# Two centred buffers and a new order of the Vector work in the first layer-norm pass, with the second pass's Pool work also reordered

A Trainium2 kernel in raw Bass, reviewed for correctness before it was run.

## The reference

~~~python
import numpy as np
import jax
import jax.numpy as jnp
def _softmax(x, axis=-1):
    return jax.nn.softmax(x, axis=axis)
def _gelu(x):
    return jax.nn.gelu(x, approximate=True)
def _silu(x):
    return jax.nn.silu(x)
def _sigmoid(x):
    return jax.nn.sigmoid(x)
def _layernorm(x, axis=-1, eps=1e-05):
    m = jnp.mean(x, axis=axis, keepdims=True)
    v = jnp.var(x, axis=axis, keepdims=True)
    return (x - m) / jnp.sqrt(v + eps)
def _scatter_add(tgt, idx, src, axis=0):
    return tgt.at[idx].add(src)
def _segment_sum(src, seg, n):
    return jax.ops.segment_sum(src, seg, n)
kernel_name = 'mk_gnn_preln_d2_gnn_r32_7553ad'
def setup_inputs(seed: int=0):
    np.random.seed(seed)
    _w = jnp.asarray
    def _rec_inputs():
        import jax
        import jax.numpy as jnp
        _gk = jax.random.key(seed)
        x = -0.0005121 + 1.001 * jax.random.normal(jax.random.fold_in(_gk, 1), (50000, 64), jnp.float32)
        src = jax.random.randint(jax.random.fold_in(_gk, 2), (50000,), 0, 50000, jnp.int32)
        dst = jnp.minimum((50000 * jax.random.uniform(jax.random.fold_in(_gk, 3), (50000,)) ** 2.0).astype(jnp.int32), 49999)
        _o = jnp.argsort(dst, stable=True)
        src = src[_o]
        dst = dst[_o]
        edge_type_32 = jax.random.randint(jax.random.fold_in(_gk, 13), (50000,), 0, 32, jnp.int32)
        return (x, src, dst, edge_type_32)
    x, src, dst, edge_type_32 = _rec_inputs()
    def _L0_gnn_setup():
        import jax, jax.numpy as jnp
        import numpy as np
        N, E, D = (50000, 25000, 64)
        key = jax.random.key(seed)
        ks = jax.random.split(key, 8)
        s = 1.0 / np.sqrt(2 * D)
        inp = {'node_emb': jax.random.normal(ks[0], (N, D), dtype=jnp.float32), 'edge_index': jax.random.randint(ks[1], (2, E), 0, N, dtype=jnp.int64), 'W1': jax.random.normal(ks[2], (2 * D, D), dtype=jnp.float32) * s, 'b1': jnp.zeros((D,), dtype=jnp.float32), 'W2': jax.random.normal(ks[3], (D, D), dtype=jnp.float32) * (1.0 / np.sqrt(D)), 'b2': jnp.zeros((D,), dtype=jnp.float32), 'Wg': jax.random.normal(ks[4], (D, D), dtype=jnp.float32) * (1.0 / np.sqrt(D)), 'bg': jnp.zeros((D,), dtype=jnp.float32)}
        return inp
    _L0_gnn_all = _L0_gnn_setup()
    _L0_gnn_in = {k: v for k, v in _L0_gnn_all.items() if k in ('W1', 'b1', 'W2', 'b2', 'Wg', 'bg')}
    del _L0_gnn_all
    def _L1_gnn_setup():
        import jax, jax.numpy as jnp
        import numpy as np
        N_NODES = 3125
        N_EDGES = 50000
        IN_FEAT = 64
        OUT_FEAT = 64
        NUM_RELS = 32
        NUM_BASES = 8
        key = jax.random.key(seed)
        k = jax.random.split(key, 8)
        feat = jax.random.normal(k[0], (N_NODES, IN_FEAT), dtype=jnp.float32)
        coeff = jax.random.normal(k[1], (NUM_RELS, NUM_BASES), dtype=jnp.float32) * (1.0 / np.sqrt(NUM_RELS))
        W = jax.random.normal(k[2], (NUM_BASES, IN_FEAT, OUT_FEAT), dtype=jnp.float32) * (1.0 / np.sqrt(IN_FEAT))
        h_bias = jnp.zeros((OUT_FEAT,), dtype=jnp.float32)
        loop_weight = jax.random.normal(k[3], (IN_FEAT, OUT_FEAT), dtype=jnp.float32) * (1.0 / np.sqrt(IN_FEAT))
        src = jax.random.randint(k[4], (N_EDGES,), 0, N_NODES, dtype=jnp.int64)
        dst = jnp.sort(jax.random.randint(k[5], (N_EDGES,), 0, N_NODES, dtype=jnp.int64))
        etypes = jax.random.randint(k[6], (N_EDGES,), 0, NUM_RELS, dtype=jnp.int64)
        return {'feat': feat, 'coeff': coeff, 'W': W, 'h_bias': h_bias, 'loop_weight': loop_weight, 'src': src, 'dst': dst, 'etypes': etypes}
    _L1_gnn_all = _L1_gnn_setup()
    _L1_gnn_in = {k: v for k, v in _L1_gnn_all.items() if k in ('coeff', 'W', 'h_bias', 'loop_weight')}
    del _L1_gnn_all
    return {'x': x, 'src': src, 'dst': dst, 'edge_type_32': edge_type_32, 'L0_gnn_W1': _L0_gnn_in['W1'], 'L0_gnn_b1': _L0_gnn_in['b1'], 'L0_gnn_W2': _L0_gnn_in['W2'], 'L0_gnn_b2': _L0_gnn_in['b2'], 'L0_gnn_Wg': _L0_gnn_in['Wg'], 'L0_gnn_bg': _L0_gnn_in['bg'], 'L1_gnn_coeff': _L1_gnn_in['coeff'], 'L1_gnn_W': _L1_gnn_in['W'], 'L1_gnn_h_bias': _L1_gnn_in['h_bias'], 'L1_gnn_loop_weight': _L1_gnn_in['loop_weight']}
def reference(x, src, dst, edge_type_32, L0_gnn_W1, L0_gnn_b1, L0_gnn_W2, L0_gnn_b2, L0_gnn_Wg, L0_gnn_bg, L1_gnn_coeff, L1_gnn_W, L1_gnn_h_bias, L1_gnn_loop_weight):
    import jax
    import jax.numpy as jnp
    def _L0_gnn_ref(node_emb, edge_index, W1, b1, W2, b2, Wg, bg):
        import jax, jax.numpy as jnp
        import numpy as np
        src, dst = (edge_index[0], edge_index[1])
        pair_emb = jnp.concatenate([node_emb[src], node_emb[dst]], axis=-1)
        h = jax.nn.relu(pair_emb @ W1 + b1)
        interaction = h @ W2 + b2
        gate = jax.nn.sigmoid(interaction @ Wg + bg)
        gated = interaction * gate
        N = node_emb.shape[0]
        summed = jax.ops.segment_sum(gated, src, num_segments=N)
        counts = jax.ops.segment_sum(jnp.ones((src.shape[0],), dtype=gated.dtype), src, num_segments=N)
        pooled = summed / jnp.maximum(counts, 1.0)[:, None]
        return pooled
    def _L1_gnn_ref(feat, coeff, W, h_bias, loop_weight, src, dst, etypes):
        import jax, jax.numpy as jnp
        import numpy as np
        N_NODES = 3125
        N_EDGES = 50000
        IN_FEAT = 64
        OUT_FEAT = 64
        NUM_RELS = 32
        NUM_BASES = 8
        N, F = feat.shape
        R, B = coeff.shape
        O = W.shape[-1]
        seg = dst * R + etypes
        msgs = feat[src]
        agg_rel = jax.ops.segment_sum(msgs, seg, num_segments=N * R)
        agg_rel = agg_rel.reshape(N, R, F)
        agg = jnp.einsum('nrf,rb->nbf', agg_rel, coeff).reshape(N, B * F)
        h = agg @ W.reshape(B * F, O)
        h = h + h_bias
        h = h + feat @ loop_weight
        return jax.nn.relu(h)
    edge_index = jnp.stack([src, dst])
    h = jnp.maximum(_layernorm(x, axis=-1), 0.0)
    x = x + _L0_gnn_ref(h, edge_index, L0_gnn_W1, L0_gnn_b1, L0_gnn_W2, L0_gnn_b2, L0_gnn_Wg, L0_gnn_bg)
    h = jnp.maximum(_layernorm(x, axis=-1), 0.0)
    x = x + _L1_gnn_ref(h, L1_gnn_coeff, L1_gnn_W, L1_gnn_h_bias, L1_gnn_loop_weight, src, dst, edge_type_32)
    return x
_drawn_inputs = setup_inputs
def setup_inputs(seed=0):
    import zlib
    import numpy as np
    out = dict(_drawn_inputs(seed))
    spreads = {'L0_gnn_b1': (0.0, 0.285),
     'L0_gnn_b2': (0.0, 0.1),
     'L0_gnn_bg': (0.0, 0.8),
     'L1_gnn_h_bias': (0.0, 0.1)}
    factors = {}
    for name, (base, spread) in spreads.items():
        noise = np.random.default_rng([zlib.crc32(name.encode()), seed]).standard_normal(out[name].shape)
        drawn = base * np.exp(spread * noise) if base else spread * noise
        out[name] = jnp.asarray(drawn.astype(out[name].dtype))
    for name, factor in factors.items():
        out[name] = (out[name] * factor).astype(out[name].dtype)
    return out
~~~

## The kernel before

This version passed the check below.

Parts that the change does not touch are left out, as marked.

~~~python
from contextlib import ExitStack
import concourse.bass as bass
from concourse import mybir
ALU = mybir.AluOpType
ACT = mybir.ActivationFunctionType
AX = mybir.AxisListType
F32 = mybir.dt.float32
F16 = mybir.dt.float16
BF16 = mybir.dt.bfloat16
I32 = mybir.dt.int32
ds = bass.ds
N = 50000
E = 50000
D = 64
RELS, BASES = 32, 8
P = 128
R = 4
GN = P * R
NG = -(-N // GN)
LASTP = (N - (NG - 1) * GN) // R
EP, ET = 125, 400
TG = 4
SG = ET // TG
NT = NG * TG
ES = NT // TG
STEPS = ES + NG - 1
PB = 4
W = D + 1
EPS = 1e-5
NB = NG // 2
BT = 2 * R
assert EP * ET == E and NT * P >= E and ES == NG and NB * 2 == NG and (N - (NG - 1) * GN) % R == 0
def gnn_kernel(nc, x, src, dst, etype, w1, b1, w2, b2, wg, bg, coeff, wb, hbias, loopw, out):
    with ExitStack() as ctx:
        def sb(name, shape, dt=F32):
            return ctx.enter_context(nc.sbuf_tensor(name, shape, dt))
        def ps(name, dt=F32, cols=512):
            return ctx.enter_context(nc.psum_tensor(name, [P, cols], dt))
        def sem(name):
            return ctx.enter_context(nc.semaphore(name))
        h_dram = nc.dram_tensor("h_rows", [N, D], F32)
        h1_dram = nc.dram_tensor("h1_rows", [N, 4 * D], BF16)
        x1_dram = nc.dram_tensor("x1_rows", [N, D], F32)
        T = sb("node_table", [P, NG, R, W])
# ... lines 45 to 226 left out
        PAIRS = (NB - 1) // 2
# ... lines 228 to 235 left out
        def over_turns(eng, body, last):
# ... lines 237 to 241 left out
            for c in range(2 * PAIRS - 2, last + 1):
                body(c, c % 2, c // 2)
        def within(c):
            return not isinstance(c, int) or 0 <= c < NB
        def name_of(c):
# ... lines 247 to 255 left out
        def has(s, ahead):
            return not isinstance(s, int) or s + ahead < ES
        def wait(eng, signal, value):
            if not isinstance(value, int) or value > 0:
                eng.wait_ge(signal, value)
        def moved(q, uses):
            return (uses + 1) * 16 if q is not None else uses * 16 + 32
        def moved_pass(b):
# ... lines 264 to 267 left out
        def done(ins):
            nc.vector.wait_ge(vdone, begun(ins))
        def begun(ins):
            ins.then_inc(vdone, 1)
            own[1] += 1
            return own[0] + own[1]
# ... lines 274 to 281 left out
        def _(sp):
# ... lines 283 to 299 left out
            for b in range(2):
                load(x, b, b)
            def first(c, b, uses):
                if within(c + 2):
                    sp.wait_ge(centred, c + 1)
                    load(x, c + 2, b)
                if within(c - 1):
                    sp.wait_ge(hb_ready[1 - b], uses + b)
                    block_dma(sp, h_dram, hb[1 - b], name_of(c - 1), False, hb_stored[1 - b])
            over_turns(sp, first, NB)
            sp.wait_ge(centred, NB)
            for b in range(2):
                load(x, b, b)
            def second(c, b, uses):
                if within(c):
                    sp.wait_ge(x1_ready, c + 1)
                    if within(c + 2):
                        load(x, c + 2, b)
                    block_dma(sp, x1_dram, x1b[b], name_of(c), False, x1_stored[b])
                if within(c - 2):
                    sp.wait_ge(hi16_twice, c - 1)
                    sp.wait_ge(lo16_ready, c - 1)
                    block_dma(sp, h1_dram, h16[b], name_of(c - 2), False, h16_stored[b])
            over_turns(sp, second, NB + 1)
            for b in range(2):
                sp.wait_ge(x1_stored[b], moved_pass(b))
            def load_x1(q, b, uses):
                wait(sp, out_ready[b], uses)
                block_dma(sp, x1_dram, xb[b], q, True, x_loaded[b])
            over_blocks(sp, load_x1)
        @block.gpsimd
        def _(pool):
            nc.gpsimd.iota(iota512[:, :], [[1, R], [R, P]], base=0, channel_multiplier=0,
                           allow_small_or_imprecise_dtypes=True).then_inc(consts, 1)
            nc.gpsimd.iota(iota16[:, :], [[1, NT]], base=0, channel_multiplier=0,
                           allow_small_or_imprecise_dtypes=True).then_inc(consts, 1)
            nc.gpsimd.iota(rel3[:, :], [[0, 3], [1, RELS]], base=0, channel_multiplier=0,
                           allow_small_or_imprecise_dtypes=True).then_inc(consts, 1)
            nc.gpsimd.iota(group_base[:, :], [[GN, NG]], base=0, channel_multiplier=0,
                           allow_small_or_imprecise_dtypes=True).then_inc(consts, 1)
            nc.gpsimd.iota(ones32[:, :], [[1, P]], base=0, channel_multiplier=-1,
                           allow_small_or_imprecise_dtypes=True).then_inc(consts, 1)
            def scale_lo(s):
                with pool.Fori(0, ET // PB) as i:
                    for b in range(PB):
                        t = i * PB + b
                        pool.wait_ge(eq_ready, s * ET + t + 1)
                        nc.gpsimd.tensor_tensor(lo_hot[b][:, 2, :], eq_hot[b][:, :],
                                                part[2][:, ds(t, 1)].broadcast_to([EP, P]),
                                                ALU.mult).then_inc(pool_scaled, 1)
            scale_lo(0)
            scale_lo(1)
            def gather(layer, table, buf, s, b, i):
                pool.wait_ge(idx_ready[b], layer * (ES // 2) + i + 1)
                if not isinstance(s, int) or s >= 2:
                    pool.wait_ge(rows_turned, layer * ES + s - 1)
                pool.sem_inc(gathers_started, 1)
                for u in range(TG):
                    for e, dest in enumerate(buf(b, u)):
                        pool.indirect_dma_start(
                            out=dest, out_offset=None, in_=table[:, :],
                            in_offset=bass.IndirectOffsetOnAxis(ap=idx[b][:, e, u:u + 1], axis=0)
                        ).then_inc(gathered[b], 16)
            for b in range(2):
                pool.wait_ge(hb_stored[b], moved_pass(b))
            over_sets(pool, lambda s, b, i: gather(
                0, h_dram, lambda b, u: (rows[b][:, u, 0, :], rows[b][:, u, 1, :]), s, b, i))
            def mean_of_messages(c, b):
                pool.wait_ge(counts_inverted, c + 1)
                wait(pool, x1_ready, c)
                nc.gpsimd.tensor_tensor(
                    pooled, block_of(T, c)[:, :, 0:D],
                    st[b][:, 6, :].rearrange("p (t o) -> p t o", o=1).broadcast_to([P, BT, D]),
                    ALU.mult).then_inc(pooled_ready, 1)
            def second(c, b, uses):
                o = 1 - b
                if within(c - 1):
                    pool.wait_ge(hi16_ready, c)
                    wait(pool, lo16_ready, c - 1)
                    nc.gpsimd.tensor_tensor(hrest[:, :, :], hb[o][:, :, :], h16[o][:, :, 0:D],
                                            ALU.subtract).then_inc(rest16_ready, 1)
                if within(c + 1):
                    mean_of_messages(c + 1, o)
                if within(c - 1):
                    pool.wait_ge(rest16_ready, c)
                    pool.wait_ge(mid16_ready, c)
                    nc.gpsimd.tensor_tensor(h16[o][:, :, 2 * D:3 * D], hrest[:, :, :], h16[o][:, :, D:2 * D],
                                            ALU.subtract).then_inc(lo16_ready, 1)
            pool.wait_ge(rows_turned, ES)
            mean_of_messages(0, 0)
            over_turns(pool, second, NB)
            for b in range(2):
                pool.wait_ge(h16_stored[b], moved_pass(b))
            def fold(s):
                pool.wait_ge(weighed_ready, s * TG + TG)
                nc.gpsimd.tensor_tensor(half[:, :, :, :].rearrange("p u b f -> p u (b f)"),
                                        weighed[:, :, 0:4, :].rearrange("p u b f -> p u (b f)"),
                                        weighed[:, :, 4:8, :].rearrange("p u b f -> p u (b f)"),
                                        ALU.add).then_inc(half_ready, 1)
                pool.wait_ge(half_ready, s + 1)
                nc.gpsimd.tensor_tensor(quarter[:, :, :, :].rearrange("p u b f -> p u (b f)"),
                                        half[:, :, 0:2, :].rearrange("p u b f -> p u (b f)"),
                                        half[:, :, 2:4, :].rearrange("p u b f -> p u (b f)"),
                                        ALU.add).then_inc(quarter_ready, 1)
                pool.wait_ge(quarter_ready, s + 1)
                if not isinstance(s, int) or s >= 1:
                    pool.wait_ge(msg_ready, ES + s)
                nc.gpsimd.tensor_tensor(msum[:, :, :], quarter[:, :, 0, :], quarter[:, :, 1, :],
                                        ALU.add).then_inc(msum_ready, 1)
            def gather_and_fold(s, b, i):
                if isinstance(s, int) and s < 2:
                    return
                gather(1, h1_dram, lambda b, u: (rows16[b][:, u, :],), s, b, i)
                fold(s - 2)
            for s in range(2):
                gather(1, h1_dram, lambda b, u: (rows16[b][:, u, :],), s, s, 0)
            over_sets(pool, gather_and_fold)
            fold(ES - 2)
            fold(ES - 1)
            def store_out(q, b, uses):
                pool.wait_ge(out_ready[b], uses + 1)
                block_dma(pool, out, hb[b], q, False, out_stored[b])
            over_blocks(pool, store_out)
            for b in range(2):
                pool.wait_ge(out_stored[b], moved_pass(b))
        @block.scalar
        def _(act):
            act.wait_ge(w2_turned, 1)
            nc.scalar.activation(w2T[:, :], p_tr[0:D, 0:D + 1], ACT.Copy).then_inc(w2_copied, 1)
            act.wait_ge(wprep, 3)
            def norm(base):
                def body(c, b, uses):
                    o = 1 - b
                    if within(c - 1):
                        act.wait_ge(var_ready, base + c)
                        nc.scalar.activation(st[o][:, 3, :], st[o][:, 2, :], ACT.Sqrt, bias=eps[:, 0:1],
                                             scale=1.0 / D).then_inc(dev_ready, 1)
                    if base and within(c - 2):
                        act.wait_ge(looped, c - 1)
                        nc.scalar.activation(block_of(T, c - 2)[:, :, 0:D],
                                             p_out[:, :].rearrange("p (t f) -> p t f", f=D), ACT.Copy).then_inc(loop_added, 1)
                    if base and within(c - 1):
                        act.wait_ge(hb_ready[o], PAIRS + 1 - o + uses + b)
                        nc.scalar.activation(h16[o][:, :, 0:D], hb[o][:, :, :], ACT.Copy).then_inc(hi16_ready, 1)
                    if within(c):
                        act.wait_ge(centred, base + c + 1)
                        nc.scalar.activation(sq[:, :, :], cen[:, :, :], ACT.Square).then_inc(squared, 1)
                    if base and within(c - 1):
                        act.wait_ge(h1_turned, c)
                        nc.scalar.activation(hbT[:, :], p_tr[:, :], ACT.Copy).then_inc(h1_copied, 1)
                        act.wait_ge(rest16_ready, c)
                        nc.scalar.activation(h16[o][:, :, D:2 * D], hrest[:, :, :], ACT.Copy).then_inc(mid16_ready, 1)
                return body
            over_turns(act, norm(0), NB)
            def scale_lo(s):
                with act.Fori(0, ET // PB) as i:
                    for b in range(PB):
                        t = i * PB + b
                        act.wait_ge(eq_ready, s * ET + t + 1)
                        for c in range(2):
                            m = nc.scalar.activation(lo_hot[b][:, c, :], eq_hot[b][:, :], ACT.Copy,
                                                     scale=part[c][:, ds(t, 1)])
                        m.then_inc(act_scaled, 1)
            scale_lo(0)
            scale_lo(1)
            def parts(layer, s, b):
                n = layer * ES + s
                act.wait_ge(msum_ready, n + 1)
                nc.scalar.activation(msg_hi[b][:, :, 0:D], msum[:, :, :], ACT.Copy).then_inc(hi_ready, 1)
                act.wait_ge(rest_ready, n + 1)
                nc.scalar.activation(msg_mid[b][:, :, :], mrest[:, :, :], ACT.Copy).then_inc(mid_ready, 1)
            def copy_turned(s):
                act.wait_ge(rows_turned, s + 1)
                nc.scalar.activation(rowsT[:, :], p_tr[:, :], ACT.Copy).then_inc(turned_copied, 1)
            def hidden(s):
                act.wait_ge(hid_ready, s + 1)
                nc.scalar.activation(hidT[0:D, :], p_mm[0:D, :], ACT.Relu, bias=b1s[:, 0:1]).then_inc(hidT_ready, 1)
            def gates(s):
                act.wait_ge(pre_ready, s + 1)
                nc.scalar.activation(gate[:, :, :], p_out[:, :].rearrange("p (u e f) -> p u e f", u=TG, e=2)[:, :, 1, :],
                                     ACT.Tanh, scale=0.5).then_inc(gate_ready, 1)
            def layer0(s, b, i):
                if has(s, 1):
# ... lines 483 to 513 left out
        def _(pe):
# ... lines 515 to 520 left out
            def zero(bank, cols):
                return mm(bank[:, 0:cols], zero16[0:EP, 0:P], zero16[0:EP, 0:cols], start=True, stop=False,
                          skip_group_check=True)
            def add(out_, lhsT, rhs):
                return mm(out_, lhsT, rhs, start=False, stop=False, skip_group_check=True)
            run = (p_run, p_tr)
            def source_keys(t):
                return lambda u: kept_hot[:, ds(t * (TG * NG) + u * NG, NG)], kept_hot[:, ds(t * (TG * NG), TG * NG)]
            def destination_keys(b):
                return lambda u: key_hot[b][:, u * NG:(u + 1) * NG], key_hot[b][:, :]
            def over_unsorted(body):
                for b in range(2):
# ... lines 533 to 579 left out
            def move(s):
# ... lines 581 to 584 left out
                with pe.Fori(0, ET // PB) as i:
                    for b in range(PB):
# ... lines 587 to 593 left out
                        pe.wait_ge(pool_scaled, n + 1)
                        add(pk[2][:, 0:NT], lo_hot[b][:, 2, :], hi_hot[b][:, :]).then_inc(place_used, 1)
            move(0)
            move(1)
# ... lines 598 to 616 left out
            def turn0(s, b, i):
                pe.wait_ge(gathered[b], 2 * 16 * TG * (i + 1))
                wait(pe, turned_copied, s)
                for u in range(TG):
                    m = nc.tensor.transpose(p_tr[:, u * P:(u + 1) * P],
# ... lines 622 to 626 left out
            def outputs(s):
                pe.wait_ge(hidT_ready, s + 1)
                wait(pe, msum_ready, s)
                for u in range(TG):
                    m = mm(p_out[:, u * P:(u + 1) * P], hidT[:, u * P:(u + 1) * P], w2s[:, :],
# ... lines 632 to 645 left out
            over_sets(pe, layer0)
            def loop_block(q, b, uses):
                c = uses * 2 + b if q is not None else NB - 1
                pe.wait_ge(hb_ready[b], (PAIRS + 1 - b) + uses + 1)
                wait(pe, h1_copied, c)
                for j in range(4):
                    m = nc.tensor.transpose(p_tr[:, j * P:(j + 1) * P],
                                            hb[b][:, 2 * j:2 * j + 2, :].rearrange("p t f -> p (t f)"), ident[:, :])
                m.then_inc(h1_turned, 1)
                pe.wait_ge(h1_copied, c + 1)
                wait(pe, loop_added, c)
                for k in range(3):
                    mm(p_out[:, :], onesb[0:1, :], hbias3[k][0:1, :].rearrange("p (o f) -> p o f", o=1).broadcast_to([1, BT, D]),
# ... lines 659 to 664 left out
            def turn1(s, b, i):
                pe.wait_ge(rel_ready, s + 1)
                wait(pe, relT_ready, s)
                for u in range(TG):
                    m = nc.tensor.transpose(p_rel[0:3 * RELS, u * P:(u + 1) * P], rel_hot[:, u, :], ident16[:, :])
# ... lines 670 to 676 left out
                pe.wait_ge(relT_ready, s + 1)
                wait(pe, cof_ready, s)
                for u in range(TG):
                    m = mm(p_out[:, u * BASES:(u + 1) * BASES], rel_hotT[:, u * P:(u + 1) * P], cpart[:, :],
                           start=(u == 0), stop=(u == TG - 1), skip_group_check=True)
                m.then_inc(cof_made, 1)
            def edges(s):
                pe.wait_ge(turned_copied, ES + s + 1)
                for u in range(TG):
                    wait(pe, weighed_ready, (s - 1) * TG + u + 1)
                    for n, (h, k) in enumerate(((0, 0), (0, 1), (1, 2))):
                        m = mm(pk[u][:, :], rows16T[:, u, h, :], wparts[k][:, :, :].rearrange("p b f -> p (b f)"),
# ... lines 689 to 701 left out
        def _(dve):
            v = nc.vector
            dve.wait_ge(consts, 5)
            v.tensor_scalar(tri[:, :], ones32[:, :], 0.0, None, ALU.is_gt).then_inc(vdone, 1)
            v.tensor_scalar(trc[:, :], ones32[:, :], 0.0, None, ALU.is_le).then_inc(vdone, 1)
            v.tensor_scalar(ident[:, :], ones32[:, :], 0.0, None, ALU.is_equal).then_inc(vdone, 1)
            v.tensor_scalar(ident16[:, :], ones32[:, :], 0.0, None, ALU.is_equal).then_inc(vdone, 1)
            dve.wait_ge(vdone, 4)
            own[1] = 4
            v.tensor_copy(identb[:, :], ident[:, :])
# ... lines 712 to 724 left out
            dve.wait_ge(w2_folded, 1)
            v.tensor_scalar(w2s[:, 0:D], w2s[:, 0:D], 0.5, None, ALU.mult)
            v.tensor_tensor(w2s[:, D:2 * D], p_mm[0:D + 1, 0:D], bgs[:, :], ALU.add).then_inc(weights_ready, 1)
            done(v.tensor_copy(c3b[0][:, :], c3[:, :]))
            done(v.tensor_tensor(c3r[:, :], c3[:, :], c3b[0][:, :], ALU.subtract))
            done(v.tensor_copy(c3b[1][:, :], c3r[:, :]))
            done(v.tensor_tensor(c3[:, :], c3r[:, :], c3b[1][:, :], ALU.subtract))
            done(v.tensor_copy(c3b[2][:, :], c3[:, :]))
            for k in range(3):
                done(v.tensor_copy(cpart[k * RELS:(k + 1) * RELS, :], c3b[k][k * RELS:(k + 1) * RELS, :]))
            done(v.tensor_copy(hbias3[0][:, :], hbias_s[:, :]))
            done(v.tensor_tensor(hbias_r[:, :], hbias_s[:, :], hbias3[0][:, :], ALU.subtract))
            done(v.tensor_copy(hbias3[1][:, :], hbias_r[:, :]))
            done(v.tensor_tensor(hbias3[2][:, :], hbias_r[:, :], hbias3[1][:, :], ALU.subtract))
            done(v.tensor_copy(wparts[0][:, :, :], wcat[:, :, :]))
            done(v.tensor_tensor(wcat_r[:, :, :], wcat[:, :, :], wparts[0][:, :, :], ALU.subtract))
            done(v.tensor_copy(wparts[1][:, :, :], wcat_r[:, :, :]))
            done(v.tensor_tensor(wparts[2][:, :, :], wcat_r[:, :, :], wparts[1][:, :, :], ALU.subtract))
            done(v.tensor_copy(wparts[2][0:D, :, :], wparts[0][0:D, :, :]))
            dve.wait_ge(loaded_edges, 48)
            done(v.tensor_scalar(e_tmp[:, :], e_src[:, :], 5, None, ALU.arith_shift_right))
            done(v.tensor_copy(part[0][:, :], e_tmp[:, :]))
            done(v.tensor_scalar(e_tmp[:, :], e_src[:, :], 31, 5, ALU.bitwise_and, ALU.logical_shift_left))
            done(v.tensor_scalar(e_tm2[:, :], e_dst[:, :], 11, None, ALU.arith_shift_right))
            done(v.tensor_tensor(e_tm3[:, :], e_tmp[:, :], e_tm2[:, :], ALU.bitwise_or))
            done(v.tensor_copy(part[1][:, :], e_tm3[:, :]))
            done(v.tensor_scalar(e_tmp[:, :], e_dst[:, :], 2047, None, ALU.bitwise_and))
            done(v.tensor_scalar(part[2][:, :], e_tmp[:, :], 1.0, None, ALU.add))
            done(v.tensor_copy(part[3][:, :], e_typ[:, :]))
            for k, e in enumerate((e_src, e_dst)):
                done(v.tensor_scalar(e_tmp[:, :], e[:, :], 9, None, ALU.arith_shift_right))
                done(v.tensor_copy(key[k][:, :], e_tmp[:, :]))
            def invert_counts(c, b):
                done(v.tensor_scalar(st[b][:, 5, :], block_of(T, c)[:, :, D:W].rearrange("p t w -> p (t w)"), 1.0, None, ALU.max))
                v.reciprocal(st[b][:, 6, :], st[b][:, 5, :]).then_inc(counts_inverted, 1)
            def norms(second):
                base = NB if second else 0
                X = x1b if second else xb
                def body(c, b, uses):
                    o = 1 - b
                    if within(c):
                        dve.wait_ge(x_loaded[b], moved(name_of(c), uses) + (moved_pass(b) if second else 0))
                        if second:
                            wait(dve, x1_stored[b], uses * 16)
                            dve.wait_ge(pooled_ready, c + 1)
                            v.tensor_tensor(x1b[b][:, :, :], xb[b][:, :, :], pooled, ALU.add).then_inc(x1_ready, 1)
                    if within(c - 1):
                        dve.wait_ge(squared, base + c)
                        v.tensor_reduce(st[o][:, 2, :], sq[:, :, :], AX.X, ALU.add).then_inc(var_ready, 1)
                    if within(c):
                        if second:
                            dve.wait_ge(x1_ready, c + 1)
                        done(v.tensor_reduce(st[b][:, 0, :], X[b][:, :, :], AX.X, ALU.add))
                        mean = begun(v.tensor_scalar(st[b][:, 1, :], st[b][:, 0, :], 1.0 / D, None, ALU.mult))
                    if within(c - 1):
                        dve.wait_ge(dev_ready, base + c)
                        inverse = begun(v.reciprocal(st[o][:, 4, :], st[o][:, 3, :]))
                        used = uses - 1 + b
                        wait(dve, h16_stored[o] if second else hb_stored[o], used * 16)
                        if second and within(c - 3):
                            dve.wait_ge(h1_turned, c - 2)
                        dve.wait_ge(vdone, inverse)
                        v.scalar_tensor_tensor(
                            out=hb[o][:, :, :], in0=cen[:, :, :], scalar=0.0,
                            in1=st[o][:, 4, :].rearrange("p (t o) -> p t o", o=1).broadcast_to([P, BT, D]),
                            op0=ALU.max, op1=ALU.mult).then_inc(hb_ready[o], 1)
                    if second and within(c + 1):
                        invert_counts(c + 1, o)
                    if within(c):
                        dve.wait_ge(vdone, mean)
                        if within(c - 1):
                            dve.wait_ge(hb_ready[o], (PAIRS + 1 - o if second else 0) + uses + b)
                        v.tensor_tensor(cen[:, :, :], X[b][:, :, :],
                                        st[b][:, 1, :].rearrange("p (t o) -> p t o", o=1).broadcast_to([P, BT, D]),
                                        ALU.subtract).then_inc(centred, 1)
                    if second and within(c - 1):
                        dve.wait_ge(hb_ready[o], PAIRS + 1 - o + uses + b)
                        v.tensor_copy(h16[o][:, :, 3 * D:4 * D], hb[o][:, :, :]).then_inc(hi16_twice, 1)
                per = 4 if second else 3
                for c in range(4):
                    body(c, c % 2, c // 2)
                loop_starts()
                with dve.Fori(2, PAIRS - 1) as i:
                    for b in range(2):
                        turn((i - 2) * 2 + b, per)
                        body(i * 2 + b, b, i)
                loop_ends(2 * PAIRS - 6, per)
                for c in range(2 * PAIRS - 2, NB + 1):
                    body(c, c % 2, c // 2)
            norms(False)
            for b in range(2):
                dve.wait_ge(hb_stored[b], moved_pass(b))
            def over_unsorted(body):
                for b in range(2):
                    body(b, b)
                with dve.Fori(1, SG // 2) as i:
                    for b in range(2):
                        body(i * 2 + b, b)
            def source_hots(t):
                for u in range(TG):
                    m = v.tensor_scalar(kept_hot[:, ds(t * (TG * NG) + u * NG, NG)], iota16[0:EP, 0:NG],
                                        key[0][:, ds(t * TG + u, 1)], None, ALU.is_equal)
                m.then_inc(kept_ready, 1)
            def destination_hots(t, b, i):
                dve.wait_ge(key_used[b], i)
                for u in range(TG):
                    m = v.tensor_scalar(key_hot[b][:, u * NG:(u + 1) * NG], iota16[0:EP, 0:NG],
                                        key[1][:, ds(t * TG + u, 1)], None, ALU.is_equal)
                m.then_inc(key_ready, 1)
            for b in range(2):
# ... lines 835 to 842 left out
            for s in range(2):
                dve.wait_ge(counted, s + 1)
                done(v.tensor_copy(totals[:, :], (p_run, p_tr)[s][:, 0:NG]))
                done(v.tensor_tensor_scan(starts[:, :], ones32[:, 0:NG], totals[:, :], 0.0, ALU.mult, ALU.add))
                v.tensor_tensor(starts[:, :], starts[:, :], totals[:, :], ALU.subtract).then_inc(starts_ready, 1)
            def places(s, t, hots):
                dve.wait_ge(ranks_ready[s], t + 1)
                if not isinstance(t, int) or t > 0:
                    dve.wait_ge(ranks_read[s], t)
                for u in range(TG):
                    m = v.scalar_tensor_tensor(out=junk[:, s * TG + u, :], in0=(p_run, p_tr)[s][0:EP, u * NG:(u + 1) * NG],
                                               scalar=1.0, in1=hots(u), op0=ALU.mult, op1=ALU.mult,
                                               accum_out=pos_f[s][:, ds(t * TG + u, 1)])
                m.then_inc(ranks_read[s], 1)
            def ranked(t, b, i):
                destination_hots(t, b, SG // 2 + i + 1)
                if not isinstance(t, int) or t > 0:
                    places(1, t - 1, lambda u: key_hot[1 - b][:, u * NG:(u + 1) * NG])
                places(0, t, lambda u: kept_hot[:, ds(t * (TG * NG) + u * NG, NG)])
# ... lines 862 to 868 left out
            def sort(s):
                dve.wait_ge(ranks_read[s], SG)
                done(v.tensor_copy(e_tmp[:, :], pos_f[s][:, :]))
                done(v.tensor_scalar(e_tm2[:, :], e_tmp[:, :], 7, None, ALU.arith_shift_right))
                done(v.tensor_scalar(e_tm3[:, :], e_tmp[:, :], P - 1, None, ALU.bitwise_and))
                done(v.tensor_copy(place_hi[:, :], e_tm2[:, :]))
                done(v.tensor_copy(place_lo[:, :], e_tm3[:, :]))
                with dve.Fori(0, ET // PB) as i:
                    for b in range(PB):
                        t = i * PB + b
                        dve.wait_ge(place_used, s * ET + t + 1)
                        v.tensor_scalar(eq_hot[b][:, :], iota16[0:EP, 0:P], place_lo[:, ds(t, 1)], None,
                                        ALU.is_equal).then_inc(eq_ready, 1)
                        m = v.tensor_scalar(hi_hot[b][:, :], iota16[0:EP, :], place_hi[:, ds(t, 1)], None, ALU.is_equal)
                        if s:
                            m = v.tensor_scalar(lo_hot[b][:, 3, :], iota16[0:EP, 0:P], place_lo[:, ds(t, 1)],
                                                part[3][:, ds(t, 1)], ALU.is_equal, ALU.mult)
                        m.then_inc(place_ready, 1)
                dve.wait_ge(place_used, (s + 1) * ET + PB)
                done(v.tensor_copy(dec_i[0][:, :], pk[1][:, 0:NT]))
                done(v.tensor_scalar(dec_i[1][:, :], dec_i[0][:, :], 5, None, ALU.arith_shift_right))
                done(v.tensor_copy(dec[0][:, :], dec_i[1][:, :]))
                done(v.scalar_tensor_tensor(out=dec[1][:, :], in0=pk[0][:, 0:NT], scalar=32.0, in1=dec[0][:, :],
# ... lines 892 to 909 left out
                done(v.tensor_scalar(dec[0][:, :], pk[2][:, 0:NT], 0.0, -65536.0, ALU.is_equal, ALU.mult))
                v.tensor_tensor(node[s][:, :], seg[:, :], dec[0][:, :], ALU.add).then_inc(pieces_read, 1)
                dve.wait_ge(pieces_read, s + 1)
            def put_idx(layer, s, b):
# ... lines 914 to 924 left out
            def steps(layer, s):
                g0 = dve.value_load(first_group[layer][0:1, ds(s, 1)], min_val=0, max_val=NG - 1)
                g1 = dve.value_load(first_group[layer][0:1, ds(s + 1, 1)], min_val=0, max_val=NG - 1)
                with dve.Fori(g0, g1 + 1) as g:
                    k = s + g + layer * STEPS
                    for u in range(TG):
                        dve.wait_ge(hot_used, k * TG + u + 1)
                        v.tensor_scalar(hot[u][:, :, :].rearrange("p r n -> p (r n)"), iota512[:, :],
                                        group_base[:, ds(g, 1)], node[layer][:, ds(s * TG + u, 1)],
                                        ALU.add, ALU.is_equal).then_inc(hot_ready, 1)
                    dve.wait_ge(hot_used, (k + 2) * TG)
                    dve.wait_ge(step_added, k + 1)
                    tg = T[:, ds(g, 1), :, :].rearrange("p g r w -> p (g r w)")
                    v.tensor_tensor(tg, tg, p_run[:, 0:R * W], ALU.add).then_inc(step_added, 1)
            def next_idx(layer, s, b, i):
                if has(s, 2):
# ... lines 941 to 946 left out
            def parts(layer, s, b):
                n = layer * ES + s
                dve.wait_ge(hi_ready, n + 1)
                v.tensor_tensor(mrest[:, :, :], msum[:, :, :], msg_hi[b][:, :, 0:D], ALU.subtract).then_inc(rest_ready, 1)
                dve.wait_ge(mid_ready, n + 1)
                v.tensor_tensor(msg_lo[b][:, :, :], mrest[:, :, :], msg_mid[b][:, :, :], ALU.subtract).then_inc(msg_ready, 1)
            dve.sem_inc(hot_used, TG)
            def message(s):
                dve.wait_ge(gate_ready, s + 1)
                v.scalar_tensor_tensor(out=msum[:, :, :], in0=gate[:, :, :], scalar=1.0,
                                       in1=p_out[:, :].rearrange("p (u e f) -> p u e f", u=TG, e=2)[:, :, 0, :],
                                       op0=ALU.add, op1=ALU.mult).then_inc(msum_ready, 1)
            def layer0(s, b, i):
                steps(0, s)
# ... lines 961 to 973 left out
            def relations(s):
                wait(dve, rel_turned, s)
                for u in range(TG):
                    m = v.tensor_scalar(rel_hot[:, u, :], rel3[:, :], srt_typ[:, ds(s * TG + u, 1)], None, ALU.is_equal)
                m.then_inc(rel_ready, 1)
            def weigh(s, b):
                dve.wait_ge(cof_ready, s + 1)
                wait(dve, half_ready, s)
                for u in range(TG):
                    dve.wait_ge(edge_ready, s * TG + u + 1)
                    v.tensor_tensor(weighed[:, u, :, :], pk[u][:, :].rearrange("p (b f) -> p b f", b=BASES),
                                    cof[b][:, u, :].rearrange("p (b o) -> p b o", o=1).broadcast_to([P, BASES, D]),
                                    ALU.mult).then_inc(weighed_ready, 1)
            def layer1(s, b, i):
                if has(s, 2):
# ... lines 989 to 1002 left out
            dve.wait_ge(step_added, 2 * STEPS + 1)
            def third(q, b, uses):
                Tb = (T[:, ds(q * 2, 2), :, :] if q is not None else T[:, NG - 2:NG, :, :]).rearrange("p g r w -> p (g r) w")
                dve.wait_ge(x_loaded[b], moved(q, uses) + 2 * moved_pass(b))
                wait(dve, out_stored[b], uses * 16)
                v.scalar_tensor_tensor(out=hb[b][:, :, :], in0=Tb[:, :, 0:D], scalar=0.0, in1=xb[b][:, :, :],
                                       op0=ALU.max, op1=ALU.add).then_inc(out_ready[b], 1)
            over_blocks(dve, third)
_INS = ['x', 'src', 'dst', 'edge_type_32', 'L0_gnn_W1', 'L0_gnn_b1', 'L0_gnn_W2', 'L0_gnn_b2', 'L0_gnn_Wg', 'L0_gnn_bg',
        'L1_gnn_coeff', 'L1_gnn_W', 'L1_gnn_h_bias', 'L1_gnn_loop_weight']
def kernel(**inputs):
# ... lines 1014 to 1019 left out
    for name in _INS:
        a = _np.ascontiguousarray(inputs[name])
        arrays[f"in_{name}"] = a
        args.append(nc.dram_tensor(f"in_{name}", a.shape, _mybir.dt.from_np(a.dtype), kind="ExternalInput").ap())
    args.append(nc.dram_tensor("out_0", (N, D), F32, kind="ExternalOutput").ap())
# ... lines 1025 to 1028 left out
~~~

## The change

The first layer-norm pass should overlap better across the Vector and Scalar engines. Centred blocks now alternate between `cen` and `x1b[0]`, which the second pass does not need yet, so block c can be centred before block c-1 is scaled and its square can run under that scaling. In the second pass, Pool makes the next block's mean message before it splits the current block into bf16 parts, so the Vector engine gets `pooled` sooner.

~~~diff
--- before.py
+++ after.py
@@ -372,16 +372,15 @@
                     st[b][:, 6, :].rearrange("p (t o) -> p t o", o=1).broadcast_to([P, BT, D]),
                     ALU.mult).then_inc(pooled_ready, 1)
             def second(c, b, uses):
                 o = 1 - b
+                if within(c + 1):
+                    mean_of_messages(c + 1, o)
                 if within(c - 1):
                     pool.wait_ge(hi16_ready, c)
                     wait(pool, lo16_ready, c - 1)
                     nc.gpsimd.tensor_tensor(hrest[:, :, :], hb[o][:, :, :], h16[o][:, :, 0:D],
                                             ALU.subtract).then_inc(rest16_ready, 1)
-                if within(c + 1):
-                    mean_of_messages(c + 1, o)
-                if within(c - 1):
                     pool.wait_ge(rest16_ready, c)
                     pool.wait_ge(mid16_ready, c)
                     nc.gpsimd.tensor_tensor(h16[o][:, :, 2 * D:3 * D], hrest[:, :, :], h16[o][:, :, D:2 * D],
                                             ALU.subtract).then_inc(lo16_ready, 1)
@@ -442,9 +441,10 @@
                         act.wait_ge(hb_ready[o], PAIRS + 1 - o + uses + b)
                         nc.scalar.activation(h16[o][:, :, 0:D], hb[o][:, :, :], ACT.Copy).then_inc(hi16_ready, 1)
                     if within(c):
                         act.wait_ge(centred, base + c + 1)
-                        nc.scalar.activation(sq[:, :, :], cen[:, :, :], ACT.Square).then_inc(squared, 1)
+                        centre = cen if base or b == 0 else x1b[0]
+                        nc.scalar.activation(sq[:, :, :], centre[:, :, :], ACT.Square).then_inc(squared, 1)
                     if base and within(c - 1):
                         act.wait_ge(h1_turned, c)
                         nc.scalar.activation(hbT[:, :], p_tr[:, :], ACT.Copy).then_inc(h1_copied, 1)
                         act.wait_ge(rest16_ready, c)
@@ -759,45 +759,57 @@
                 v.reciprocal(st[b][:, 6, :], st[b][:, 5, :]).then_inc(counts_inverted, 1)
             def norms(second):
                 base = NB if second else 0
                 X = x1b if second else xb
+                centred_in = (cen, cen) if second else (cen, x1b[0])
+                def mean(b):
+                    done(v.tensor_reduce(st[b][:, 0, :], X[b][:, :, :], AX.X, ALU.add))
+                    return begun(v.tensor_scalar(st[b][:, 1, :], st[b][:, 0, :], 1.0 / D, None, ALU.mult))
+                def centre(b, begun_mean):
+                    dve.wait_ge(vdone, begun_mean)
+                    v.tensor_tensor(centred_in[b][:, :, :], X[b][:, :, :],
+                                    st[b][:, 1, :].rearrange("p (t o) -> p t o", o=1).broadcast_to([P, BT, D]),
+                                    ALU.subtract).then_inc(centred, 1)
+                def scale(c, b, uses):
+                    o = 1 - b
+                    dve.wait_ge(dev_ready, base + c)
+                    inverse = begun(v.reciprocal(st[o][:, 4, :], st[o][:, 3, :]))
+                    wait(dve, h16_stored[o] if second else hb_stored[o], (uses - 1 + b) * 16)
+                    if second and within(c - 3):
+                        dve.wait_ge(h1_turned, c - 2)
+                    dve.wait_ge(vdone, inverse)
+                    v.scalar_tensor_tensor(
+                        out=hb[o][:, :, :], in0=centred_in[o][:, :, :], scalar=0.0,
+                        in1=st[o][:, 4, :].rearrange("p (t o) -> p t o", o=1).broadcast_to([P, BT, D]),
+                        op0=ALU.max, op1=ALU.mult).then_inc(hb_ready[o], 1)
                 def body(c, b, uses):
                     o = 1 - b
                     if within(c):
                         dve.wait_ge(x_loaded[b], moved(name_of(c), uses) + (moved_pass(b) if second else 0))
                         if second:
                             wait(dve, x1_stored[b], uses * 16)
                             dve.wait_ge(pooled_ready, c + 1)
                             v.tensor_tensor(x1b[b][:, :, :], xb[b][:, :, :], pooled, ALU.add).then_inc(x1_ready, 1)
+                        else:
+                            begun_mean = mean(b)
                     if within(c - 1):
                         dve.wait_ge(squared, base + c)
                         v.tensor_reduce(st[o][:, 2, :], sq[:, :, :], AX.X, ALU.add).then_inc(var_ready, 1)
-                    if within(c):
-                        if second:
-                            dve.wait_ge(x1_ready, c + 1)
-                        done(v.tensor_reduce(st[b][:, 0, :], X[b][:, :, :], AX.X, ALU.add))
-                        mean = begun(v.tensor_scalar(st[b][:, 1, :], st[b][:, 0, :], 1.0 / D, None, ALU.mult))
+                    if within(c) and second:
+                        dve.wait_ge(x1_ready, c + 1)
+                        begun_mean = mean(b)
+                    if within(c) and not second:
+                        if within(c - 2):
+                            dve.wait_ge(hb_ready[b], uses)
+                        centre(b, begun_mean)
                     if within(c - 1):
-                        dve.wait_ge(dev_ready, base + c)
-                        inverse = begun(v.reciprocal(st[o][:, 4, :], st[o][:, 3, :]))
-                        used = uses - 1 + b
-                        wait(dve, h16_stored[o] if second else hb_stored[o], used * 16)
-                        if second and within(c - 3):
-                            dve.wait_ge(h1_turned, c - 2)
-                        dve.wait_ge(vdone, inverse)
-                        v.scalar_tensor_tensor(
-                            out=hb[o][:, :, :], in0=cen[:, :, :], scalar=0.0,
-                            in1=st[o][:, 4, :].rearrange("p (t o) -> p t o", o=1).broadcast_to([P, BT, D]),
-                            op0=ALU.max, op1=ALU.mult).then_inc(hb_ready[o], 1)
+                        scale(c, b, uses)
                     if second and within(c + 1):
                         invert_counts(c + 1, o)
-                    if within(c):
-                        dve.wait_ge(vdone, mean)
+                    if second and within(c):
                         if within(c - 1):
-                            dve.wait_ge(hb_ready[o], (PAIRS + 1 - o if second else 0) + uses + b)
-                        v.tensor_tensor(cen[:, :, :], X[b][:, :, :],
-                                        st[b][:, 1, :].rearrange("p (t o) -> p t o", o=1).broadcast_to([P, BT, D]),
-                                        ALU.subtract).then_inc(centred, 1)
+                            dve.wait_ge(hb_ready[o], PAIRS + 1 - o + uses + b)
+                        centre(b, begun_mean)
                     if second and within(c - 1):
                         dve.wait_ge(hb_ready[o], PAIRS + 1 - o + uses + b)
                         v.tensor_copy(h16[o][:, :, 3 * D:4 * D], hb[o][:, :, :]).then_inc(hi16_twice, 1)
                 per = 4 if second else 3
~~~

## The check

The check is the build for the chip, then a run in the instruction-level simulator with its race detector on. The run must end, and the outputs must be finite and agree with the reference within bounds. The ways it can end:

A. it passes
B. a data race: two accesses to the same memory (SBUF, PSUM or DRAM) that nothing orders, a PSUM bank conflict among them
C. a semaphore race: a wait that different increments can meet, or an increment or clear that is not ordered with a wait and can change what the wait sees
D. deadlock or hang: instructions wait on each other for ever, whether the build finds the cycle, the simulator stops, or the run times out
E. NaN or inf turns up in an output or on the way
F. wrong values: finite, but they differ from the reference by more than the check allows
G. a read of memory that was never written or still holds another tile's data, or an access out of bounds
H. the build refuses the kernel: no space, an operand or instruction that the hardware rules do not allow, or a check of the builder such as low-precision accumulation
I. the chip stops the program with an error

## The review, before the run

Constants: NG = 98, NB = 49, PAIRS = 24. Even parity has 25 blocks and odd parity 24.

**Centred buffers, first pass.** `centre` at turn c overwrites the buffer of block c-2, which had two readers.
- ACT's Square of c-2: DVE waited `squared` >= c-1 in turn c-1.
- DVE's scaling of c-2, in turn c-1: the new `dve.wait_ge(hb_ready[b], uses)` covers it. Earlier blocks of that parity number c//2 = `uses`: c=2 waits 1, c=3 waits 1, c=48 waits 24 (blocks 0 to 46). For c=0 and 1 there is no earlier use.

ACT selects with `cen if base or b == 0 else x1b[0]`, which matches `(cen, x1b[0])`. The second pass uses `cen` on both engines.

**`sq` is still single.** ACT at turn c waits `var_ready` >= c before Square(c), so the reduction of c-1 has finished reading `sq`. DVE reads it in turn c+1 after `squared` >= c+1.

**`st` rows.** The mean is now taken at the start of turn c. Its write to `st[b]` row 1 follows the centring of c-2, through the earlier `squared` >= c-1 wait. Row 4 is rewritten only after the `hb_ready` wait, and rows 2 and 3 are ordered by `dev_ready`, `vdone` and `var_ready`. The Trainium skill's VectorE page says the drain does not protect a same-engine read after a write. The waits on the reduction, the mean and the inverse remain.

**`vdone` counts.** First pass: reduction 1, mean 2, inverse 3, so `per = 3` holds. Second pass: 1, 2, inverse 3, maximum of counts 4, so `per = 4` holds. Edge turns issue the same numbers as before.

**Progress, first pass.** `centre(c)` needs the scaling from turn c-1. `scale` needs `dev_ready` >= c. ACT produces that from `var_ready`, before it waits for `centred` >= c+1. SP's load of c+2 still waits for `centred` >= c+1, and its store of c-1 for `hb_ready`. No cycle.

**Between the passes.** The second pass first writes `x1b[0]` after `hb_stored` reaches its pass total. The stores follow every scaling, and `squared` covers ACT's last read.

**Pool reorder.** At turn c, `mean_of_messages(c + 1, o)` needs `counts_inverted` >= c+2 and `x1_ready` >= c+1, both from DVE turn c.
- Before its inversion, that DVE turn needs `pooled_ready` >= c+1 (Pool turn c-1), `squared` >= NB+c (ACT turn c-1) and `dev_ready` >= NB+c (start of ACT turn c).
- ACT reaches turn c after `rest16_ready` >= c-1, which Pool supplied in turn c-1.
- `h16_stored` concerns block c-3, whose low part Pool made in turn c-2. `h1_turned` >= c-2 also concerns block c-3.

Nothing asks for Pool's later work of turn c. Start-up: turn 0 makes mean 1 after DVE's turn-0 inversion. Turn 1 makes mean 2, then `hrest` for block 0, which ACT's turn 1 awaits. Turns 48 and 49 skip the mean.

**Pool buffers.** `pooled` is overwritten only after `x1_ready` says block c has read it. `hrest` keeps its `lo16_ready` >= c-1 wait; ACT's read of the previous `hrest` was covered by `mid16_ready`. The kept `rest16_ready` wait answers the skill's GPSIMD page, which says consecutive Pool instructions are not a barrier between cores.

**Shapes, values and build.** `x1b` must be float32, since SP stores it to a float32 tensor without a cast. Each first-pass use writes all of `[P, BT, D]` before reading. The partial block 48 has even parity and goes to `cen`. Arithmetic is unchanged. A raw loop index as a wait value is already used for `out_ready`.

**Least trusted place:** the storage behind `x1b[0]`, whose allocation is not shown. If it overlapped a constant set up before the first pass, the result would be wrong. Nothing shown indicates that; the remaining hazards close.

Chances: A 88%, B 4%, C 1%, D 2%, E 0.5%, F 3%, G 0.5%, H 0.5%, I 0.5%.

Forecast: A

## The result

The version passed the check.

## Which parts matter

Each of these was run through the same check:

- the change without its part at lines 446 to 446 (from `nc.scalar.activation(sq[:, :, :], cen[:, :, :], ACT.Square).then_inc(s`) of the kernel before: passed the check

## Why

**Two centred buffers.** In the first pass DVE now centres block c before it scales block c-1, so one `cen` would lose block c-1. Even blocks use `cen` and odd blocks use `x1b[0]`.

The buffer that turn c overwrites last held block c-2. ACT's square of it is covered by `squared` >= c-1, which DVE waited for in turn c-1. DVE's own scaling of it is covered by `dve.wait_ge(hb_ready[b], uses)`. At c = 2 and c = 3 the value is 1, and at c = 48 it is 24, the number of even blocks from 0 to 46.

Copying the second pass's form, which waits on `hb_ready[o]` with `uses + b`, would have hung. At that point in turn c, block c-1 is not yet scaled, and the same engine scales it only after `centre`. DVE would wait for its own later instruction (not run).

**`sq` stays single.** ACT waits `var_ready` >= c for its Sqrt of block c-1 before Square(c). The reduction of block c-1 has therefore finished with `sq`.

**`vdone` counts.** A middle turn still adds the reduction, the mean and the inverse, so `per` stays 3. In the second pass the inversion of counts makes it 4. Moving the first-pass mean to the start of the turn keeps it ahead of the inverse, so both keep their numbers.

**Handing `x1b[0]` to the second pass.** DVE's last first-pass scaling that reads it is block 47, in turn 48. Before that, DVE waited `squared` >= 48, which includes ACT's square of block 47. DVE then waits `hb_stored[b]` for the whole pass. Only after that does the second pass write `x1b[0]`.

**Pool order.** In turn c, Pool stands first at the wait in `mean_of_messages(c + 1, o)`, for `counts_inverted` >= c+2. DVE's turn c gives that after its scaling, which needs `dev_ready` >= NB+c from the start of ACT's turn c. ACT's turn c-1 ends with the copy that waits `rest16_ready` >= c-1, which Pool supplied in its turn c-1. The `h16_stored` and `h1_turned` waits in that scaling concern block c-3. None of them needs Pool's later work of turn c.

Had DVE's turn c needed `lo16_ready` for block c-1 before its inversion, Pool and DVE would have waited on each other (not run). Pool's two subtractions now follow each other directly, and the kept `pool.wait_ge(rest16_ready, c)` orders the read of `hrest`; the `mid16_ready` wait after it implies the same order, since ACT's copy itself waits for `rest16_ready` >= c.

**What the part left out shows.** With ACT's line put back to `cen`, the version also passed. By the code, ACT then squares `cen` in an odd first-pass turn while it still holds block c-1. Odd blocks would be scaled by the deviation of the rows in the same slots of the block before.

That is no race, because DVE next writes `cen` in turn c+1 after `squared` >= c+1. It is not uninitialised either. The values are wrong but finite: the deviation is still that of real rows with `eps` added, and the drawn rows have similar spread. They reach the output only through the gathered `h_dram` rows, while the residual is read from `x`.

So the check's bounds apparently absorb the error. Its size was not measured, and the comparison is not shown. The selection `cen if base or b == 0 else x1b[0]` is right by reading, but this check does not establish it. The storage behind `x1b[0]` is also not shown.

## On a chip

The Trainium skill's GPSIMD page says consecutive Pool instructions are not a barrier between the Q7 cores, and its VectorE page says the drain does not protect a same-engine read after a write. The code keeps the `rest16_ready` and `vdone` waits for those reads, so nothing shown predicts a failure, but no chip run and no timing gain is shown.

## The review in hindsight

The forecast was right. The deciding step was the count behind the new `hb_ready` wait: "Earlier blocks of that parity number c//2 = `uses`". With it came the argument that "Nothing asks for Pool's later work of turn c", which closes the deadlock question.

The review also compared ACT's selection with DVE's: "which matches `(cen, x1b[0])`". That comparison carries more weight than it seemed to. The run without that line passed too, so the simulator's verdict alone would not have separated the correct version from one that pairs odd blocks with another block's variance. No real flaw appears in the steps; the choice of the storage of `x1b[0]` as the least trusted place remains unsettled by the code shown.

## What to carry to other kernels

When one buffer becomes two that alternate, match the selection on every engine that reads or writes it, and recount the wait that frees each buffer by parity. Do this by reading: here a version with one reader left on the old buffer also passed, so a pass within bounds did not prove the pairing. When work on one engine is reordered, list what the awaited signal needs from the other engines and confirm that none of it, directly or through another engine, comes later in the waiter's own program.
